# A change to a kernel

A Trainium2 kernel in raw Bass. Each change is traced through the code before it is run; then its result is given, and at the end why.

## The inputs

From the reference program:

~~~python
kernel_name = 'mk_macaron_d1_jaxref_r8_44e826'
~~~

The reference program's inputs, by name, type and shape:

~~~text
L0_attn_x: float32 [1, 2048, 128]
L0_attn_Wq: float32 [128, 128]
L0_attn_bq: float32 [128]
L0_attn_Wk: float32 [128, 128]
L0_attn_bk: float32 [128]
L0_attn_Wv: float32 [128, 128]
L0_attn_bv: float32 [128]
L0_attn_Wo: float32 [128, 128]
L0_attn_bo: float32 [128]
L0_ffn_ln1_w: float32 [128]
L0_ffn_ln2_w: float32 [128]
L0_ffn_wq: float32 [128, 128]
L0_ffn_wk: float32 [128, 64]
L0_ffn_wv: float32 [128, 64]
L0_ffn_wo: float32 [128, 128]
L0_ffn_router_w: float32 [128, 8]
L0_ffn_w_gate: float32 [8, 128, 448]
L0_ffn_w_up: float32 [8, 128, 448]
L0_ffn_w_down: float32 [8, 448, 128]
~~~

## The kernel

This version passes the check below. Parts that the changes do not touch are left out, as marked.

~~~python
import numpy as np
import concourse.bass as bass
from concourse import mybir
# ... lines 4 to 9 stand in the diff
T, D = 2048, 128
TT = T // 128
H, HD = 16, 8
HPG = 4
NG = H // HPG
CH = 512
NC = T // CH
TPC = CH // 128
KROWS = 96
GUARD = 9 * HD
E, M = 8, 448
MC, MR = 4, 112
NLAYER = 3
SCALE = float(1.0 / np.sqrt(np.float32(HD)))
MASKED = -1e30
ONES = float(np.array([0x3F803F80], np.uint32).view(np.float32)[0])
# ... lines 26 to 29 left out
TOPK = 2
NSLOT = (TOPK * T + E * 127) // 128
NK = TOPK * TT
# ... lines 33 to 37 left out
def core_schedule():
# ... lines 39 to 56 left out
    operands = [0.0, 0.0] + [float("inf")] * (NG - 2)
# ... lines 58 to 141 left out
def macaron_kernel(nc, x_in, w5, b4, vecs, wo_w, rope, router, w_gate, w_up, w_down, out):
    def sb(name, shape, dt=F32):
        return nc.alloc_sbuf_tensor(name, shape, dt)
    xs = sb("xs", [128, TT, D])
    x1 = sb("x1", [128, TT, D])
    hT = sb("hT", [128, T])
    qa = sb("qa", [128, 2, HPG, T], BF16)
    ka = sb("ka", [128, 2, HPG, T], BF16)
    vv = sb("vv", [128, TT, H, HD + 1])
    probs = sb("probs", [128, 2, HPG, CH])
    rtab = probs[:, :, :, :].rearrange("p a h t -> p a (h t)")
    onat = sb("onat", [128, TT, D])
    arena = sb("arena", [128, 11 * CH])
    hn = onat
    def tmp(n):
        return arena[:, n * CH:(n + 1) * CH]
    otf = sb("otf", [128, 2, CH])
    rec = sb("rec", [128, 2, CH])
    w5s = otf[:, :, :].rearrange("p a t -> p (a t)")[:, 0:5 * D].rearrange("p (w d) -> p w d", w=5)
    b4s = sb("b4s", [128, 7])
    vbc = sb("vbc", [128, 2, D])
    wos = sb("wos", [128, D + 1])
    rts = sb("rts", [128, E])
    wgs = sb("wgs", [128, E, M])
# ... lines 166 to 175 stand in the diff
    column = sb("column", [128, 128])
# ... lines 177 to 184 stand in the diff
    ones = sb("ones", [128, 128])
    kstep = sb("kstep", [128, TT])
    jstep = sb("jstep", [128, NSLOT])
    before = sb("before", [128, E, E])
    inti = sb("inti", [128, NSLOT + TT + NK + 128], I32)
    rw = sb("rw", [128, NSLOT * E])
    cnt = sb("cnt", [128, 4, E])
    posf = sb("posf", [128, TOPK, TT])
    posi = sb("posi", [128, TOPK, TT], I32)
# ... lines 194 to 198 left out
    revi = sb("revi", [128, E], mybir.dt.int32)
    rev = sb("rev", [128, E])
# ... lines 201 to 205 left out
    m3 = arena[0:16, CH:CH + MD * 3 * 64].bitcast(BF16).rearrange("p (j l t) -> p j l t", j=MD, l=3)
    mr = arena[0:16, 0:128]
    rden = sb("rden", [128, TPC, HPG, 1])
    gw = rec[:, :, :].rearrange("p a (b t e) -> p (a b) t e", t=TT, e=E)
    gs = sb("gs", [128, 6, TT])
    ps = nc.alloc_psum_tensor("ps", [128, 8, CH], F32)
    pflat = probs[:, :, :, :].rearrange("p a h t -> p (a h t)")
    sgb = [pflat[:, i * CH:i * CH + M] for i in (0, 1)]
    acb = [pflat[:, i * CH:i * CH + M] for i in (2, 3)]
    atb = [pflat[0:MR, i * CH:(i + 1) * CH].rearrange("p (c t) -> p c t", c=MC) for i in (4, 5)]
    qsplit = nc.dram_tensor("qsplit", [3, 128, T], BF16, kind="Internal").ap()
    ksplit = nc.dram_tensor("ksplit", [5, 128, T], BF16, kind="Internal").ap()
    guard = nc.dram_tensor("guard", [MD, 3, 16, 128], BF16, kind="Internal").ap()
    tokens = nc.dram_tensor("tokens", [T, D], F32, kind="Internal").ap()
    results = nc.dram_tensor("results", [TOPK * T, D], F32, kind="Internal").ap()
    weights_loaded = nc.alloc_semaphore("weights_loaded")
    sems = []
    def sem(name):
        s = nc.alloc_semaphore(name)
        sems.append(s)
        return s
# ... lines 227 to 229 left out
    pool_s = sem("pool_s")
# ... lines 231 to 265 left out
    output_normalised = sem("output_normalised")
    dve_core_s = sem("dve_core_s")
    dve_router_s = sem("dve_router_s")
    residual_added = sem("residual_added")
    squares_ready = sem("squares_ready")
    squares_done = sem("squares_done")
    root_ready = sem("root_ready")
    h2_ready = sem("h2_ready")
# ... lines 274 to 281 stand in the diff
    places_ready = sem("places_ready")
    slots_ready = sem("slots_ready")
    tokens_stored = sem("tokens_stored")
    tile_turned = sem("tile_turned")
    tile_copied = sem("tile_copied")
    gate_up_ready = sem("gate_up_ready")
    silu_ready = sem("silu_ready")
    act_ready = sem("act_ready")
    act_turned = sem("act_turned")
    act_copied = sem("act_copied")
    down_ready = sem("down_ready")
    out_copied = sem("out_copied")
    tile_loaded = [sem(f"tile_loaded{k}") for k in range(XR)]
    results_stored = [sem(f"results_stored{k}") for k in range(OR)]
# ... lines 296 to 301 stand in the diff
    all_sems = range(min(s.num for s in sems), max(s.num for s in sems) + 1)
    assert len(all_sems) == len(sems)
    chunks, events, _ = core_schedule()
    def group_end(g):
        return HPG * sum(TPC * (c + 1) for gg, c in chunks if gg <= g)
    pbuf = [arena[:, 8 * CH:11 * CH][:, k * 3 * CH // 2:(k + 1) * 3 * CH // 2] for k in (0, 1)]
    pbuf.append(rec[:, :, :].rearrange("p a t -> p (a t)")[:, 0:3 * CH // 2])
    spare = x1[:, :, :].rearrange("p t d -> p (t d)")
# ... lines 310 to 318 left out
    def load_operands(sp, g, cols, done):
        b, heads, rows = g % 2, slice(g * HPG, (g + 1) * HPG), 3 * HD
        for r in range(3):
            for src, at, dst in ((qsplit, 0, qa), (ksplit, r * HD, ka)):
                sp.dma_start(dst[r * rows:(r + 1) * rows, b, :, cols],
                             src.rearrange("l (i h) t -> (l i) h t", h=H)[at:at + rows, heads, cols]
# ... lines 325 to 329 left out
    with nc.Block() as block:
        @block.sync
        def _(sp):
            for c in range(NC):
                rows = slice(TPC * c, TPC * (c + 1))
                sp.dma_start(xs[:, rows, :], x_in[c * CH:(c + 1) * CH, :].rearrange("(t p) d -> p t d", p=128)
# ... lines 336 to 340 left out
        def _(pool):
            pool.memset(key_guard(1), ONES).then_inc(pool_s, 1)
            pool.wait_ge(pool_s, 1)
            n = 1
            for tile, value in ((identf, 0.0), (identb, 0.0), (mask_rows, 0.0)):
                pool.memset(tile[:, :], value).then_inc(pool_s, 1)
                n += 1
# ... lines 348 to 360 stand in the diff
            pool.affine_select(out=below[:, :], in_=below[:, :], compare_op=ALU.is_ge, fill=1.0,
                               base=0, pattern=[[-1, 128]], channel_multiplier=1).then_inc(const_ready, 1)
            pool.affine_select(out=before[:, :, :], in_=before[:, :, :], compare_op=ALU.is_ge, fill=1.0,
                               base=0, pattern=[[-1, E], [1, E]], channel_multiplier=0).then_inc(const_ready, 1)
            pool.tensor_copy(jstep[:, :], inti[:, 0:NSLOT]).then_inc(const_ready, 1)
            pool.tensor_copy(kstep[:, :], inti[:, NSLOT:NSLOT + TT]).then_inc(const_ready, 1)
            for tile in (identf, identb):
                pool.affine_select(out=tile[:, :], in_=tile[:, :], compare_op=ALU.not_equal, fill=1.0,
                                   base=0, pattern=[[-1, 128]], channel_multiplier=1).then_inc(const_ready, 1)
            pool.affine_select(out=mask_rows[:, :], in_=mask_rows[:, :], compare_op=ALU.is_ge, fill=MASKED,
                               base=0, pattern=[[-1, 128]], channel_multiplier=1).then_inc(const_ready, 1)
# ... lines 372 to 376 left out
        def _(dve):
            dve.memset(vv[:, :, :, :], 1.0).then_inc(dve_s, 1)
            dve.memset(key_guard(0), ONES).then_inc(dve_s, 1)
            for c in range(NC):
                dve.wait_ge(chunk_loaded[c], 16)
                for t in range(TPC * c, TPC * (c + 1)):
                    dve.bn_stats(stats[:, t, :], xs[:, t, :]).then_inc(stats_ready, 1)
# ... lines 384 to 388 left out
    with nc.Fori(0, NLAYER) as layer:
        with nc.Block() as block:
            @block.sync
            def _(sp):
                one = bass.ds(layer, 1)
                def load_table(c):
                    sp.dma_start(rtab[:, :, c * CH:(c + 1) * CH],
# ... lines 396 to 399 left out
                sp.dma_start(vbc[:, :, :].rearrange("p v d -> p (v d)"),
                             vecs[one].broadcast_to([128, 2 * D])).then_inc(vectors_loaded, 16)
# ... lines 402 to 419 left out
                bulk = [(rts[:, :], router), (wgs[:, :, :], w_gate.rearrange("e d m -> d e m")),
                        (wus[:, :, :], w_up.rearrange("e d m -> d e m")),
                        (wds[0:MR, :, :, :], w_down.rearrange("e (c p) d -> p e c d", p=MR))]
                for ev in events:
                    if ev[0] == "maxout":
# ... lines 425 to 435 left out
                        elif j == 1:
                            sp.wait_ge(guard_zeroed, 1)
                            load_operands(sp, 1, slice(0, T), group_loaded[1])
                        if BULK <= j < BULK + len(bulk):
                            dst, src = bulk[j - BULK]
                            with sp.If(layer == 0):
                                sp.dma_start(dst, src).then_inc(weights_loaded, 16)
                    elif ev[0] == "reload" and ev[1] + 2 < NG:
                        sp.wait_ge(guard_zeroed, ev[1] + 2)
                        load_operands(sp, ev[1] + 2, slice(0, T), group_loaded[ev[1] + 2])
# ... lines 446 to 450 left out
            def _(dve):
                n = [0]
                def link(ins):
                    n[0] += 1
                    ins.then_inc(dve_s, 1)
                    dve.wait_ge(dve_s, n[0])
                dve.tensor_scalar(rst[:, 0, :], mv[:, :, 1], LN_EPS, None, ALU.add)
                dve.tensor_scalar(rst[:, 1, :], mv[:, :, 1], b4s[:, C_MUL:C_MUL + 1], b4s[:, C_ADD:C_ADD + 1],
                                  ALU.mult, ALU.add).then_inc(variance_ready, 1)
                dve.wait_ge(roots_ready, 1)
                link(dve.reciprocal(rst[:, 0:2, :], rst[:, 2:4, :]))
                def norms(c):
                    for t in range(TPC * c, TPC * (c + 1)):
                        dve.tensor_scalar(hn[:, t, :], xs[:, t, :], mv[:, t, 0:1], rst[:, 1, t:t + 1],
                                          ALU.subtract, ALU.mult).then_inc(normed, 1)
                for c in range(NC):
                    norms(c)
                def remainder(i):
                    rotation, rest = terms(i)
                    dve.wait_ge(part0_ready, i + 1)
                    dve.tensor_tensor(rest, rotation, parts(i)[:, 0, :], ALU.subtract).then_inc(remainder_ready, 1)
                for i in range(2 * NC):
# ... lines 473 to 477 left out
                    for k in (0, 1):
                        dve.wait_ge(projected, 2 * i + k + 1)
                        dve.scalar_tensor_tensor(terms(i)[k], ps[:, 2 + 2 * which + k, :],
                                                 b4s[:, 2 * which + k:2 * which + k + 1], rtab[:, k, c * CH:(c + 1) * CH],
                                                 ALU.add, ALU.mult).then_inc(terms_ready, 1)
# ... lines 483 to 490 left out
                def link(ins):
                    n[0] += 1
                    ins.then_inc(dve_core_s, 1)
                    dve.wait_ge(dve_core_s, n[0])
                for ev in events:
# ... lines 496 to 500 left out
                    if kind == "rowmax":
# ... lines 502 to 504 left out
                        dve.tensor_reduce(mpart[:, j % MD, h0:h0 + some, qt, kc],
                                          ps[:, bank, 0:some * w].rearrange("p (h w) -> p h w", h=some),
                                          axis=AX.X, op=ALU.max).then_inc(filler_used, 1)
                        if final:
# ... lines 509 to 511 left out
                            dve.tensor_reduce(mx[:, j % MD, :], mpart[:, j % MD, :, :, 0:c + 1].rearrange("p h q c -> p (h q) c"), axis=AX.X,
                                              op=ALU.max, negate=True).then_inc(maxima_ready, 1)
                    elif kind == "maxout":
# ... lines 515 to 519 left out
                        dve.tensor_tensor(mr, src, m3[:, j % MD, 0, :], ALU.subtract).then_inc(filler_used, 1)
                        dve.wait_ge(filler_used, mi)
                        link(dve.tensor_copy(m3[:, j % MD, 1, :], mr))
                        dve.tensor_tensor(m3[:, j % MD, 2, :], mr, m3[:, j % MD, 1, :],
                                          ALU.subtract).then_inc(guard_split, 1)
                    elif kind == "normalise":
# ... lines 526 to 528 left out
                        link(dve.reciprocal(rden[:, :, :, :], turned[:, :, :, HD:HD + 1]))
                        dve.tensor_tensor(
                            onat[:, TPC * c:TPC * (c + 1), 32 * g:32 * g + 32].rearrange("p q (h i) -> p q h i", i=HD),
                            turned[:, :, :, 0:HD], rden[:, :, :, :].broadcast_to([128, TPC, HPG, HD]),
                            ALU.mult).then_inc(filler_used, 1)
                        dve.wait_ge(filler_used, mi)
                        dve.engine_nop().then_inc(output_normalised, 1)
                    elif kind == "turn":
                        c = ev[1]
                        dve.tensor_scalar(hT[:, c * CH:(c + 1) * CH], ps[:, bank, :], wos[:, D:D + 1], None,
                                          ALU.add).then_inc(filler_used, 1)
                    elif kind == "project":
                        c = ev[1]
                        rows = slice(TPC * c, TPC * (c + 1))
                        y = rec[:, 0, :].rearrange("p (t d) -> p t d", d=D)
                        dve.tensor_tensor(y, ps[:, bank, :].rearrange("p (t d) -> p t d", d=D),
                                          vbc[:, V_BO:V_BO + 1, :].broadcast_to([128, TPC, D]),
                                          ALU.add).then_inc(filler_used, 1)
# ... lines 547 to 549 left out
                        with dve.If(layer == 1):
                            dve.tensor_tensor(xs[:, rows, :], xs[:, rows, :], y, ALU.add).then_inc(residual_added, 1)
                            dve.wait_ge(residual_added, c + 1)
                            for t in range(TPC * c, TPC * (c + 1)):
                                dve.bn_stats(stats[:, t, :], xs[:, t, :]).then_inc(stats_ready, 1)
# ... lines 555 to 557 left out
                        with dve.If(layer != 1):
                            dve.tensor_tensor(x1[:, rows, :], x1[:, rows, :], y, ALU.add).then_inc(residual_added, 1)
                            dve.wait_ge(residual_added, c + 1)
                            for k in range(TPC):
                                t = TPC * c + k
                                dve.tensor_tensor_reduce(rec[:, 1, k * D:(k + 1) * D], x1[:, t, :], x1[:, t, :],
                                                         1.0, 0.0, ALU.mult, ALU.add, rst[:, 2, t:t + 1]
# ... lines 565 to 567 left out
            def _(pool):
                pool.memset(guard_rows(1), 0.0).then_inc(guard_zeroed, 1)
                pool.wait_ge(guard_zeroed, 1)
                def third(i):
                    pool.wait_ge(part1_ready, i + 1)
                    pool.tensor_tensor(parts(i)[:, 2, :], terms(i)[1], parts(i)[:, 1, :],
                                       ALU.subtract).then_inc(part2_ready, 1)
                for i in range(2 * NC):
                    rotation, other = terms(i)
                    pool.wait_ge(terms_ready, 2 * i + 2)
                    pool.tensor_tensor(rotation, rotation, other, ALU.add).then_inc(rotated, 1)
# ... lines 579 to 586 left out
                for t in range(TT):
                    pool.tensor_scalar(x1[:, t, :], xs[:, t, :], mv[:, t, 0:1], rst[:, 0, t:t + 1],
                                       ALU.subtract, ALU.mult).then_inc(x1_ready, 1)
                for ev in events:
                    if ev[0] == "scores":
                        _, s, j, kt, h = ev
                        if kt >= TPC * chunks[j][1] and h == HPG - 1:
                            pool.wait_ge(probs_ready, HPG * (s + 1))
                            own = probs[:, s % 2, :, 0:128]
                            pool.affine_select(out=own, in_=own, compare_op=ALU.is_ge, fill=0.0, base=0,
                                               pattern=[[0, HPG], [1, 128]], channel_multiplier=-1
# ... lines 598 to 604 left out
            def _(act):
                act.wait_ge(variance_ready, 1)
                act.activation(rst[:, 2:4, :], rst[:, 0:2, :], ACT.Sqrt).then_inc(roots_ready, 1)
                def second(i):
                    act.wait_ge(remainder_ready, i + 1)
                    act.activation(parts(i)[:, 1, :], terms(i)[1], ACT.Copy).then_inc(part1_ready, 1)
                def turned(c):
                    act.wait_ge(tokens_turned, c + 1)
                    act.activation(hT[:, c * CH:(c + 1) * CH], ps[:, c % 2, :], ACT.Copy,
                                   scale=b4s[:, C_LN1:C_LN1 + 1]).then_inc(tokens_copied, 1)
                turned(0)
                for c in range(NC):
                    if c + 1 < NC:
                        turned(c + 1)
                    for i in (2 * c, 2 * c + 1):
# ... lines 620 to 624 left out
                        act.activation(parts(i)[:, 0, :], terms(i)[0], ACT.Copy).then_inc(part0_ready, 1)
                    act.wait_ge(values_projected, c + 1)
                    act.activation(vv[:, TPC * c:TPC * (c + 1), :, 0:HD],
                                   ps[:, 6 + c % 2, :].rearrange("p (t h d) -> p t h d", t=TPC, h=H),
                                   ACT.Copy).then_inc(values_ready, 1)
                second(2 * NC - 2)
                second(2 * NC - 1)
                for ev in events:
                    if ev[0] == "scores":
# ... lines 634 to 640 left out
                        act.activation(probs[:, s % 2, h, 0:n], ps[:, u % SB, 0:n], ACT.Exp,
                                       scale=SCALE).then_inc(probs_ready, 1)
                    elif ev[0] == "evacuate":
# ... lines 644 to 647 left out
                        act.activation(otf[:, j % 2, :], ps[:, 6 + j % 2, :], ACT.Copy).then_inc(output_copied, 1)
            @block.tensor
            def _(pe):
                def turn_tokens(c):
                    for k in range(TPC):
# ... lines 653 to 656 left out
                        ins = pe.transpose(ps[:, c % 2, k * 128:(k + 1) * 128], hn[:, t, :], identf[:, :])
                    ins.then_inc(tokens_turned, 1)
                turn_tokens(0)
                for c in range(NC):
                    pe.wait_ge(tokens_copied, c + 1)
                    for w in range(4):
                        if c:
                            pe.wait_ge(terms_ready, 4 * (c - 1) + w + 1)
                        pe.matmul(ps[:, 2 + w, :], w5s[:, w, :], hT[:, c * CH:(c + 1) * CH],
# ... lines 666 to 670 left out
                    for k in range(TPC):
                        t = TPC * c + k
                        ins = pe.matmul(ps[:, 6 + c % 2, k * 128:(k + 1) * 128], hT[:, t * 128:(t + 1) * 128],
                                        w5s[:, W_V, :], start=True, stop=True)
                    ins.then_inc(values_projected, 1)
# ... lines 676 to 679 left out
                for ev in events:
# ... lines 681 to 686 left out
                    if kind == "rowmax":
# ... lines 688 to 695 left out
                        for k in range(some):
                            dst = ps[:, bank, k * n:(k + 1) * n]
                            ins = pe.matmul(dst, qa[0:KROWS, b, h0 + k, tile * 128:(tile + 1) * 128],
                                            ka[0:KROWS, b, h0 + k, kc * CH:kc * CH + n], start=True, stop=not diag)
                            if diag:
                                ins = pe.matmul(dst[:, n - 128:n], identb[:, :], mask_rows[:, :],
                                                start=False, stop=True)
                        ins.then_inc(filler_ready, 1)
# ... lines 704 to 707 left out
                    elif kind == "normalise":
                        j = ev[1]
                        pe.wait_ge(output_copied, j + 1)
                        for k in range(TPC):
                            ins = pe.transpose(ps[:, bank, k * 128:(k + 1) * 128],
                                               otf[:, j % 2, k * 128:(k + 1) * 128], identf[:, :])
                        ins.then_inc(filler_ready, 1)
                        written = mi
                    elif kind == "turn":
                        c = ev[1]
                        pe.wait_ge(filler_used, written)
                        for k in range(TPC):
                            ins = pe.transpose(ps[:, bank, k * 128:(k + 1) * 128], onat[:, TPC * c + k, :], identf[:, :])
                        ins.then_inc(filler_ready, 1)
                        written = mi
                    elif kind == "project":
                        c = ev[1]
                        pe.wait_ge(filler_used, written)
                        for k in range(TPC):
                            t = TPC * c + k
                            ins = pe.matmul(ps[:, bank, k * 128:(k + 1) * 128], hT[:, t * 128:(t + 1) * 128],
                                            wos[:, 0:D], start=True, stop=True)
                        ins.then_inc(filler_ready, 1)
# ... lines 731 to 745 left out
                    elif kind == "values":
# ... lines 747 to 752 left out
                        if kt == 0 and j >= 2:
                            pe.wait_ge(output_copied, j - 1)
                        for h in range(HPG):
                            ins = pe.matmul(ps[32 * h:32 * h + HD + 1, 6 + j % 2, q0:CH],
                                            vv[:, kt, g * HPG + h, :], probs[:, s % 2, h, 0:CH - q0],
                                            start=kt == 0, stop=kt == TPC * (c + 1) - 1)
                        ins.then_inc(values_weighted, 1)
        with nc.Block() as block:
# ... lines 761 to 766 stand in the diff
                        for k in range(TPC):
                            t = TPC * c + k
# ... lines 769 to 780 stand in the diff
                    pe.matmul(ps[:, 7, TT * E:2 * TT * E], ones[:, :], taken, start=True, stop=True).then_inc(ranks_ready, 1)
                    pe.wait_ge(moves_ready, 1)
# ... lines 783 to 790 stand in the diff
            def _(act):
                with act.If(layer != 1):
                    act.wait_ge(squares_ready, 1)
                    act.activation(rst[:, 2, :], rst[:, 2, :], ACT.Sqrt).then_inc(root_ready, 1)
# ... lines 795 to 802 stand in the diff
                    n = [0]
                    def link(ins):
                        n[0] += 1
                        ins.then_inc(dve_router_s, 1)
                        dve.wait_ge(dve_router_s, n[0])
                    dve.tensor_scalar(rst[:, 2, :], rst[:, 2, :], 1.0 / D, RMS_EPS, ALU.mult, ALU.add).then_inc(squares_ready, 1)
                    dve.wait_ge(root_ready, 1)
                    link(dve.reciprocal(rst[:, 3, :], rst[:, 2, :]))
# ... lines 811 to 842 stand in the diff
                    a, b = tot, 3
                    step = 1
                    while step < TT:
                        dst = gw[:, b, :, :]
                        dve.tensor_copy(dst[:, 0:step, :], a[:, 0:step, :])
                        link(dve.tensor_tensor(dst[:, step:TT, :], a[:, step:TT, :], a[:, 0:TT - step, :], ALU.add))
                        a, b = dst, 10 - b
                        step *= 2
                    total = a[:, TT - 1:TT, :]
                    link(dve.tensor_tensor(gw[:, 6, :, :], a, tot, ALU.subtract))
                    over = rw[:, 0:E * TT].rearrange("p (e k) -> p e k", e=E)
                    link(dve.tensor_tensor(over, total.rearrange("p o e -> p e o").broadcast_to([128, E, TT]),
                                           kstep[:, :].rearrange("p (o k) -> p o k", o=1).broadcast_to([128, E, TT]),
                                           ALU.is_gt))
                    link(dve.tensor_reduce(cnt[:, 0, :], over, axis=AX.X, op=ALU.add))
                    tri = rw[:, 0:E * E].rearrange("p (e f) -> p e f", e=E)
                    link(dve.tensor_tensor(tri, cnt[:, 0:1, :].broadcast_to([128, E, E]), before[:, :, :], ALU.mult))
                    link(dve.tensor_reduce(cnt[:, 1, :], tri, axis=AX.X, op=ALU.add))
                    link(dve.tensor_tensor(cnt[:, 2, :], cnt[:, 0, :], cnt[:, 1, :], ALU.add))
                    past = rw[:, 0:NSLOT * E].rearrange("p (j e) -> p j e", e=E)
                    link(dve.tensor_tensor(past, jstep[:, :].rearrange("p (j o) -> p j o", o=1).broadcast_to([128, NSLOT, E]),
                                           cnt[:, 2:3, :].broadcast_to([128, NSLOT, E]), ALU.is_ge))
                    link(dve.tensor_reduce(etf[:, :], past, axis=AX.X, op=ALU.add))
                    dve.tensor_scalar(eti[:, :], etf[:, :], float(E - 1), None, ALU.min)
                    link(dve.tensor_scalar(cnt[:, 3, :], cnt[:, 1, :], 128.0, None, ALU.mult))
                    link(dve.tensor_tensor(gw[:, 6, :, :], gw[:, 6, :, :], cnt[:, 3:4, :].broadcast_to([128, TT, E]), ALU.add))
                    link(dve.tensor_tensor(gw[:, 6, :, :], gw[:, 6, :, :],
                                           ps[:, 7, 0:TT * E].rearrange("p (t e) -> p t e", e=E), ALU.add))
                    link(dve.tensor_tensor(gw[:, 3, :, :], gw[:, 6, :, :], gw[:, 2, :, :], ALU.mult))
                    link(dve.tensor_tensor(gw[:, 7, :, :], gw[:, 6, :, :], gw[:, 4, :, :], ALU.mult))
                    dve.tensor_reduce(posf[:, 0, :], gw[:, 3, :, :], axis=AX.X, op=ALU.add)
                    link(dve.tensor_reduce(posf[:, 1, :], gw[:, 7, :, :], axis=AX.X, op=ALU.add))
# ... lines 875 to 877 left out
                    link(dve.tensor_scalar(posb[:, 1, :], at, 127, None, ALU.bitwise_and))
                    link(dve.tensor_copy(posr[:, :, :], posb[:, :, :]))
                    def each(a, n):
                        return a.rearrange("p (k o) -> p k o", o=1).broadcast_to([128, NK, n])
                    def place(q):
                        ks = slice(8 * q, 8 * q + 8)
                        dve.tensor_tensor(places[:, ks, :],
                                          posr[:, 1, ks].rearrange("p (k o) -> p k o", o=1).broadcast_to([128, 8, 128]),
                                          column[:, :].rearrange("p (o c) -> p o c", o=1).broadcast_to([128, 8, 128]),
                                          ALU.is_equal).then_inc(places_ready, 1)
                    hit = onat[:, :, :].rearrange("p t d -> p (t d)")[:, 0:NK * NSLOT].rearrange("p (k u) -> p k u", k=NK)
                    link(dve.tensor_tensor(hit, each(posr[:, 0, :], NSLOT),
# ... lines 890 to 905 stand in the diff
                    sp.wait_ge(h2_ready, TT)
                    sp.dma_start(tokens.rearrange("(t p) d -> p t d", p=128), h2).then_inc(tokens_stored, 16)
                    sp.wait_ge(tokens_stored, 16)
        with nc.Block() as block:
            @block.gpsimd
            def _(pool):
                with pool.If(layer != 1):
                    def gather(u):
                        if u >= XR:
                            pool.wait_ge(tile_turned, u - XR + 1)
                        pool.indirect_dma_start(xring[:, u % XR, :], None, tokens,
                                                bass.IndirectOffsetOnAxis(ap=from_row[:, u:u + 1], axis=0)
# ... lines 918 to 920 left out
                    for u in range(NSLOT):
# ... lines 922 to 924 left out
                        pool.indirect_dma_start(results, bass.IndirectOffsetOnAxis(ap=to_row[:, u:u + 1], axis=0),
                                                obuf[:, u % OR, :], None, bounds_check=TOPK * T - 1,
                                                oob_is_err=False).then_inc(results_stored[u % OR], 16)
                    for k in range(XR):
                        pool.wait_ge(tile_loaded[k], 16 * len(range(k, NSLOT, XR)))
                    for k in range(OR):
                        pool.wait_ge(results_stored[k], 16 * len(range(k, NSLOT, OR)))
# ... lines 932 to 938 stand in the diff
                    pool.dma_reset(swdge_sems)
            @block.sync
            def _(sp):
                with sp.If(layer != 1):
                    for k in range(OR):
                        sp.wait_ge(results_stored[k], 16 * len(range(k, NSLOT, OR)))
                    for c in range(NC):
                        rows = slice(c * CH, (c + 1) * CH)
                        sp.dma_start(arena[:, rows].rearrange("p (t d) -> p t d", d=D),
                                     results[rows, :].rearrange("(t p) d -> p t d", p=128)
# ... lines 949 to 955 stand in the diff
            @block.tensor
            def _(pe):
                def turn(u):
                    pe.wait_ge(tile_loaded[u % XR], 16 * (u // XR + 1))
                    if u:
                        pe.wait_ge(tile_copied, u)
                    pe.transpose(ps[:, 7, 0:128], xring[:, u % XR, :], identf[:, :]).then_inc(tile_turned, 1)
                with pe.If(layer != 1):
                    turn(0)
                    experts = []
                    for i in range(NSLOT + 2):
                        if i + 1 < NSLOT:
                            turn(i + 1)
                        if i < NSLOT:
                            expert = pe.value_load(eti[0:1, i:i + 1], min_val=0, max_val=E - 1)
                            experts.append(expert)
                            pe.wait_ge(tile_copied, i + 1)
                            if i >= 2:
                                pe.wait_ge(act_ready, i - 1)
                            for k, w in ((0, wgs), (1, wus)):
                                pe.matmul(ps[:, 2 * (i % 2) + k, 0:M], xt[:, i % 2, :],
                                          w[:, bass.ds(expert, 1), :].rearrange("p o m -> p (o m)"),
                                          start=True, stop=True).then_inc(gate_up_ready, 1)
                        if 1 <= i <= NSLOT:
                            u = i - 1
                            pe.wait_ge(act_ready, u + 1)
                            if u >= 2:
                                pe.wait_ge(act_copied, u - 1)
                            for k in range(MC):
                                ins = pe.transpose(ps[0:MR, 4 + u % 2, k * 128:(k + 1) * 128],
                                                   acb[u % 2][:, k * MR:(k + 1) * MR], identf[:, :])
                            ins.then_inc(act_turned, 1)
                        if i >= 2:
# ... lines 989 to 992 left out
                            for k in range(MC):
                                ins = pe.matmul(ps[:, 6, 0:D], atb[u % 2][:, k, :],
                                                wds[0:MR, bass.ds(experts[u], 1), k, :].rearrange("p o d -> p (o d)"),
                                                start=k == 0, stop=k == MC - 1)
                            ins.then_inc(down_ready, 1)
            @block.scalar
            def _(act):
                def copy_turned(u):
# ... lines 1001 to 1003 left out
                    act.activation(xt[:, u % 2, :], ps[:, 7, 0:128], ACT.Copy).then_inc(tile_copied, 1)
                with act.If(layer != 1):
                    copy_turned(0)
                    for i in range(NSLOT + 1):
                        if i + 1 < NSLOT:
                            copy_turned(i + 1)
                        if i < NSLOT:
                            act.wait_ge(gate_up_ready, 2 * i + 1)
                            if i >= 2:
                                act.wait_ge(act_ready, i - 1)
                            act.activation(sgb[i % 2], ps[:, 2 * (i % 2), 0:M], ACT.Silu).then_inc(silu_ready, 1)
                        if i:
                            u = i - 1
                            act.wait_ge(act_turned, u + 1)
                            if u >= 2:
                                act.wait_ge(down_ready, u - 1)
                            act.activation(atb[u % 2], ps[0:MR, 4 + u % 2, :].rearrange("p (c t) -> p c t", c=MC),
                                           ACT.Copy).then_inc(act_copied, 1)
                    for k in range(OR):
                        act.wait_ge(results_stored[k], 16 * len(range(k, NSLOT, OR)))
                    for c in range(NC):
                        rows = slice(T + c * CH, T + (c + 1) * CH)
# ... lines 1026 to 1031 stand in the diff
                    for c in range(NC):
                        rows = slice(TPC * c, TPC * (c + 1))
                        dve.scalar_tensor_tensor(x1[:, rows, :], x1[:, rows, :], 0.5, xs[:, rows, :],
                                                 ALU.mult, ALU.add).then_inc(halved, 1)
                    for i in range(NSLOT + 2):
                        if i < NSLOT:
                            dve.wait_ge(silu_ready, i + 1)
# ... lines 1039 to 1046 stand in the diff
                            if u >= OR:
                                dve.wait_ge(results_stored[u % OR], 16 * (u // OR))
                            dve.tensor_copy(obuf[:, u % OR, :], ps[:, 6, 0:D]).then_inc(out_copied, 1)
# ... lines 1050 to 1060 stand in the diff
                        for t in range(TPC * c, TPC * (c + 1)):
                            dve.bn_aggr(mv[:, t, :], stats[:, t, :]).then_inc(squares_done, 1)
                    dve.wait_ge(squares_done, 2 * TT)
        nc.all_engine_barrier(sems_to_clear=all_sems)
def rotary_tables():
    i = np.arange(HD // 2, dtype=np.float32)
    pos = np.arange(T, dtype=np.float32)
    ffn = pos[:, None] * (np.float32(1.0) / np.float32(10000.0) ** (2 * i / np.float32(HD)))[None, :]
    att = pos[:, None] * (np.float32(10000.0) ** (np.float32(-2.0) * i / np.float32(HD)))[None, :]
    tabs = []
    for angle, sign in ((ffn, -1.0), (att, 1.0), (ffn, -1.0)):
        angle = angle.astype(np.float32)
        cos, sin = np.cos(angle), np.sin(angle)
        c8 = np.concatenate([cos, cos], 1).T
        s8 = np.concatenate([np.float32(sign) * sin, sin], 1).T
        tabs.append(np.stack([np.repeat(c8, H, 0), np.repeat(s8, H, 0)], 1))
    return np.ascontiguousarray(np.stack(tabs).astype(np.float32))
def kernel(**inputs):
# ... lines 1079 to 1085 left out
    def heads(w):
        return np.repeat(w.reshape(D, -1, HD), rep, axis=1).reshape(D, H * HD)
    fq, fk, fv = v[f + "wq"], heads(v[f + "wk"]), heads(v[f + "wv"])
    ffn5 = np.stack([fq, fq[:, other_half], fk, fk[:, other_half], fv], 1)
    aq, ak, av = v[a + "Wq"].T, v[a + "Wk"].T, v[a + "Wv"].T
    att5 = np.stack([aq, aq, ak, ak, av], 1)
    zero, one = np.zeros(D, np.float32), np.ones(D, np.float32)
# ... lines 1093 to 1098 left out
    wo_f, wo_a = v[f + "wo"], v[a + "Wo"].T
    by_dim = np.arange(H * HD).reshape(H, HD).T.reshape(-1)
# ... lines 1101 to 1103 left out
    arrays = {
        "x_in": v[a + "x"].reshape(T, D),
# ... lines 1106 to 1108 left out
        "wo_w": np.stack([np.concatenate([w, b.reshape(D, 1)], 1)
# ... lines 1110 to 1119 left out
    out = nc.dram_tensor("out", (T, D), F32, kind="ExternalOutput").ap()
    macaron_kernel(nc, *args, out)
    r = run(nc, [arrays], core_ids=[0])
    return r.results[0]["out"].reshape(1, T, D)
~~~

## The check

Each version is built for the chip and then run in the instruction-level simulator with its race detector on. The run must end, and the outputs must be finite and agree with the reference within bounds. A version can fail by a data race, a semaphore race, a deadlock, NaN or inf, wrong values, a read of memory that it has not written, or a refusal by the build. The simulator fills memory that was never written with NaN and refuses most reads of bytes that still belong to an earlier tile. The race detector takes semaphore waits and drains, with what follows from them, as order. Queue order serves between TensorE's matmuls and transposes, except in the row-tile case below; on another engine it does not order a compute instruction's write after an earlier compute instruction's read, whatever the distance. It also counts as data races, when nothing orders them, two engines on one PSUM bank and 32-partition quadrant, reads included; two matmuls from different row tiles of one tiling mode into one bank and quadrant; and two Pool instructions in which different Q7 cores both read or both write the same 16 partitions, the cores being counted from each operand's start partition. A wait on an engine's compute instruction covers its earlier compute instructions. Most reads of SBUF or PSUM bytes last written under another tensor's name are refused, padding included.

## Change 1, to the kernel above

~~~diff
--- before.py
+++ after.py
@@ -4,6 +4,7 @@
 F32 = mybir.dt.float32
 BF16 = mybir.dt.bfloat16
 I32 = mybir.dt.int32
+F16 = mybir.dt.float16
 ALU = mybir.AluOpType
 ACT = mybir.ActivationFunctionType
 AX = mybir.AxisListType
@@ -166,10 +167,10 @@
     wus = sb("wus", [128, E, M])
     wds = sb("wds", [128, E, MC, D])
     h2 = arena[:, 0:T].rearrange("p (t d) -> p t d", d=D)
-    moves = arena[:, T:T + NK * 2 * NSLOT].rearrange("p (k s u) -> p k s u", k=NK, s=2)
-    xr0 = T + NK * 2 * NSLOT
+    moves = arena[:, T:T + NK * NSLOT // 2].bitcast(F16).rearrange("p (k u) -> p k u", k=NK)
+    xr0 = T + NK * NSLOT // 2
     xring = arena[:, xr0:xr0 + XR * D].rearrange("p (b c) -> p b c", b=XR)
-    places = probs[:, :, :, :].rearrange("p a h t -> p (a h t)").rearrange("p (k c) -> p k c", k=NK)
+    places = rtab[:, 0, :].bitcast(F16).rearrange("p (k c) -> p k c", k=NK)
     xt = hT[:, 0:2 * 128].rearrange("p (b t) -> p b t", b=2)
     obuf = hT[:, 256:256 + OR * D].rearrange("p (b d) -> p b d", b=OR)
     number = sb("number", [128, TOPK, TT])
@@ -177,8 +178,7 @@
     top_w = sb("top_w", [128, TOPK, TT])
     posr = sb("posr", [128, 2, NK])
     posb = sb("posb", [128, 2, NK], I32)
-    slot_w = sb("slot_w", [128, NSLOT])
-    slot_f = sb("slot_f", [128, NSLOT])
+    slot_f = sb("slot_f", [128, 4, NSLOT])
     to_row = sb("to_row", [128, NSLOT], I32)
     from_row = sb("from_row", [128, NSLOT], I32)
     below = sb("below", [128, 128])
@@ -274,8 +274,8 @@
     h2_turned = sem("h2_turned")
     h2_copied = sem("h2_copied")
     logits_ready = sem("logits_ready")
-    logits_shifted = sem("logits_shifted")
-    logits_exp = sem("logits_exp")
+    gap_ready = sem("gap_ready")
+    gap_exp = sem("gap_exp")
     taken_ready = sem("taken_ready")
     ranks_ready = sem("ranks_ready")
     moves_ready = sem("moves_ready")
@@ -296,6 +296,7 @@
     results_loaded = [sem(f"results_loaded{c}") for c in range(NC)]
     seconds_loaded = [sem(f"seconds_loaded{c}") for c in range(NC)]
     halved = sem("halved")
+    firsts_weighted = sem("firsts_weighted")
     output_stored = sem("output_stored")
     sum_ready = sem("sum_ready")
     swdge_sems = range(tile_loaded[0].num, results_stored[-1].num + 1)
@@ -348,13 +349,14 @@
             pool.iota(revi[:, :], pattern=[[-1, E]], base=E, channel_multiplier=0).then_inc(pool_s, 1)
             pool.iota(inti[:, 0:NSLOT], pattern=[[1, NSLOT]], base=0, channel_multiplier=0).then_inc(pool_s, 1)
             pool.iota(inti[:, NSLOT:NSLOT + TT], pattern=[[128, TT]], base=0, channel_multiplier=0).then_inc(pool_s, 1)
-            pool.iota(inti[:, NSLOT + TT:NSLOT + TT + NK], pattern=[[T, TOPK], [128, TT]], base=-TOPK * T,
-                      channel_multiplier=1).then_inc(pool_s, 1)
+            pool.iota(inti[:, NSLOT + TT:NSLOT + 2 * TT], pattern=[[128, TT]], base=1, channel_multiplier=1).then_inc(pool_s, 1)
+            pool.iota(inti[:, NSLOT + 2 * TT:NSLOT + 3 * TT], pattern=[[-128, TT]], base=-1,
+                      channel_multiplier=-1).then_inc(pool_s, 1)
             pool.iota(inti[:, NSLOT + TT + NK:], pattern=[[1, 128]], base=0, channel_multiplier=0).then_inc(pool_s, 1)
             pool.memset(below[:, :], 0.0).then_inc(pool_s, 1)
             pool.memset(ones[:, :], 1.0).then_inc(pool_s, 1)
             pool.memset(before[:, :, :], 0.0).then_inc(pool_s, 1)
-            pool.wait_ge(pool_s, n + 8)
+            pool.wait_ge(pool_s, n + 9)
             pool.tensor_copy(number[:, :, :].rearrange("p k t -> p (k t)"),
                              inti[:, NSLOT + TT:NSLOT + TT + NK]).then_inc(const_ready, 1)
             pool.tensor_copy(column[:, :], inti[:, NSLOT + TT + NK:]).then_inc(const_ready, 1)
@@ -761,6 +763,13 @@
             @block.tensor
             def _(pe):
                 with pe.If(layer != 1):
+                    def logits(c):
+                        pe.wait_ge(h2_copied, c + 1)
+                        for t in range(TPC * c, TPC * (c + 1)):
+                            ins = pe.matmul(ps[:, 6, t * E:(t + 1) * E], hT[:, t * 128:(t + 1) * 128], rts[:, :],
+                                            start=True, stop=True)
+                        ins.then_inc(logits_ready, 1)
+                    pe.wait_ge(weights_loaded, 64)
                     for c in range(NC):
                         if c >= 2:
                             pe.wait_ge(h2_copied, c - 1)
@@ -769,12 +778,9 @@
                             pe.wait_ge(h2_ready, t + 1)
                             ins = pe.transpose(ps[:, 4 + c % 2, k * 128:(k + 1) * 128], h2[:, t, :], identf[:, :])
                         ins.then_inc(h2_turned, 1)
-                    pe.wait_ge(weights_loaded, 64)
-                    for t in range(TT):
-                        pe.wait_ge(h2_copied, t // TPC + 1)
-                        ins = pe.matmul(ps[:, 6, t * E:(t + 1) * E], hT[:, t * 128:(t + 1) * 128], rts[:, :],
-                                        start=True, stop=True)
-                    ins.then_inc(logits_ready, 1)
+                        if c:
+                            logits(c - 1)
+                    logits(NC - 1)
                     pe.wait_ge(taken_ready, 1)
                     taken = gw[:, 5, :, :].rearrange("p t e -> p (t e)")
                     pe.matmul(ps[:, 7, 0:TT * E], below[:, :], taken, start=True, stop=True)
@@ -783,8 +789,7 @@
                     for q in range(NK // 8):
                         pe.wait_ge(places_ready, q + 1)
                         for k in range(8 * q, 8 * q + 8):
-                            ins = pe.matmul(ps[:, 4, 0:2 * NSLOT], places[:, k, :],
-                                            moves[:, k, :, :].rearrange("p s u -> p (s u)"),
+                            ins = pe.matmul(ps[:, 4, 0:NSLOT], places[:, k, :], moves[:, k, :],
                                             start=k == 0, stop=k == NK - 1)
                     ins.then_inc(slots_ready, 1)
             @block.scalar
@@ -795,8 +800,8 @@
                     for c in range(NC):
                         act.wait_ge(h2_turned, c + 1)
                         act.activation(hT[:, c * CH:(c + 1) * CH], ps[:, 4 + c % 2, :], ACT.Copy).then_inc(h2_copied, 1)
-                    act.wait_ge(logits_shifted, 1)
-                    act.activation(gw[:, 0, :, :], gw[:, 0, :, :], ACT.Exp).then_inc(logits_exp, 1)
+                    act.wait_ge(gap_ready, 1)
+                    act.activation(gs[:, 0, :], gs[:, 5, :], ACT.Exp).then_inc(gap_exp, 1)
             @block.vector
             def _(dve):
                 with dve.If(layer != 1):
@@ -811,32 +816,23 @@
                     for t in range(TT):
                         dve.scalar_tensor_tensor(h2[:, t, :], x1[:, t, :], rst[:, 3, t:t + 1], vbc[:, V_LN2, :],
                                                  ALU.mult, ALU.mult).then_inc(h2_ready, 1)
-                    dve.wait_ge(logits_ready, 1)
+                    dve.wait_ge(logits_ready, NC)
                     lg = ps[:, 6, 0:TT * E].rearrange("p (t e) -> p t e", e=E)
                     shape = [128, TT, E]
                     def wide(k):
                         return gs[:, k, :].rearrange("p (t o) -> p t o", o=1).broadcast_to(shape)
                     revb = rev[:, :].rearrange("p (o e) -> p o e", o=1).broadcast_to(shape)
-                    link(dve.tensor_reduce(gs[:, 0, :], lg, axis=AX.X, op=ALU.max))
-                    dve.tensor_tensor(gw[:, 0, :, :], lg, wide(0), ALU.subtract).then_inc(logits_shifted, 1)
-                    dve.wait_ge(logits_exp, 1)
-                    link(dve.tensor_reduce(gs[:, 1, :], gw[:, 0, :, :], axis=AX.X, op=ALU.add))
-                    link(dve.reciprocal(gs[:, 0, :], gs[:, 1, :]))
-                    link(dve.tensor_tensor(gw[:, 1, :, :], gw[:, 0, :, :], wide(0), ALU.mult))
                     def pick(src, dst, peak, at):
                         link(dve.tensor_reduce(gs[:, peak, :], src, axis=AX.X, op=ALU.max))
                         link(dve.tensor_tensor(gw[:, 7, :, :], src, wide(peak), ALU.is_equal))
                         link(dve.tensor_tensor(gw[:, 7, :, :], gw[:, 7, :, :], revb, ALU.mult))
                         link(dve.tensor_reduce(gs[:, at, :], gw[:, 7, :, :], axis=AX.X, op=ALU.max))
                         link(dve.tensor_tensor(dst, revb, wide(at), ALU.is_equal))
-                    pick(gw[:, 1, :, :], gw[:, 2, :, :], 2, 3)
-                    link(dve.scalar_tensor_tensor(gw[:, 3, :, :], gw[:, 2, :, :], -2.0, gw[:, 1, :, :], ALU.mult, ALU.add))
+                    pick(lg, gw[:, 2, :, :], 2, 3)
+                    link(dve.scalar_tensor_tensor(gw[:, 3, :, :], gw[:, 2, :, :], MASKED, lg, ALU.mult, ALU.add))
                     pick(gw[:, 3, :, :], gw[:, 4, :, :], 4, 3)
                     dve.tensor_tensor(gw[:, 5, :, :], gw[:, 2, :, :], gw[:, 4, :, :], ALU.add).then_inc(taken_ready, 1)
-                    link(dve.tensor_tensor(gs[:, 5, :], gs[:, 2, :], gs[:, 4, :], ALU.add))
-                    link(dve.reciprocal(gs[:, 0, :], gs[:, 5, :]))
-                    for k in range(TOPK):
-                        dve.scalar_tensor_tensor(top_w[:, k, :], gs[:, 2 + 2 * k, :], 0.5, gs[:, 0, :], ALU.mult, ALU.mult)
+                    dve.tensor_tensor(gs[:, 5, :], gs[:, 4, :], gs[:, 2, :], ALU.subtract).then_inc(gap_ready, 1)
                     dve.wait_ge(ranks_ready, 1)
                     tot = gw[:, 0, :, :]
                     link(dve.tensor_copy(tot, ps[:, 7, TT * E:2 * TT * E].rearrange("p (t e) -> p t e", e=E)))
@@ -890,16 +886,25 @@
                                            jstep[:, :].rearrange("p (o u) -> p o u", o=1).broadcast_to([128, NK, NSLOT]),
                                            ALU.is_equal))
                     place(0)
-                    dve.tensor_tensor(moves[:, :, 0, :], hit, each(number[:, :, :].rearrange("p k t -> p (k t)"), NSLOT), ALU.mult)
-                    dve.tensor_tensor(moves[:, :, 1, :], hit, each(top_w[:, :, :].rearrange("p k t -> p (k t)"), NSLOT),
+                    dve.tensor_tensor(moves, hit, each(number[:, :, :].rearrange("p k t -> p (k t)"), NSLOT),
                                       ALU.mult).then_inc(moves_ready, 1)
                     for q in range(1, NK // 8):
                         place(q)
+                    dve.wait_ge(gap_exp, 1)
+                    link(dve.tensor_scalar(gs[:, 1, :], gs[:, 0, :], 1.0, None, ALU.add))
+                    link(dve.reciprocal(gs[:, 2, :], gs[:, 1, :]))
+                    dve.tensor_scalar(top_w[:, 0, :], gs[:, 2, :], 0.5, None, ALU.mult)
+                    dve.scalar_tensor_tensor(top_w[:, 1, :], gs[:, 2, :], 0.5, gs[:, 0, :], ALU.mult, ALU.mult)
                     dve.wait_ge(slots_ready, 1)
-                    dve.tensor_copy(slot_w[:, :], ps[:, 4, NSLOT:2 * NSLOT])
-                    link(dve.tensor_scalar(slot_f[:, :], ps[:, 4, 0:NSLOT], float(TOPK * T), None, ALU.add))
-                    link(dve.tensor_copy(to_row[:, :], slot_f[:, :]))
-                    link(dve.tensor_scalar(from_row[:, :], to_row[:, :], T - 1, None, ALU.bitwise_and))
+                    found = ps[:, 4, 0:NSLOT]
+                    link(dve.tensor_copy(slot_f[:, 0, :], found))
+                    link(dve.scalar_tensor_tensor(slot_f[:, 1, :], slot_f[:, 0, :], -1.0, slot_f[:, 0, :], ALU.mult, ALU.max))
+                    dve.tensor_scalar(from_row[:, :], slot_f[:, 1, :], -1.0, 0.0, ALU.add, ALU.max)
+                    dve.tensor_scalar(slot_f[:, 2, :], slot_f[:, 0, :], 0.0, float(T), ALU.is_lt, ALU.mult)
+                    link(dve.tensor_scalar(slot_f[:, 3, :], slot_f[:, 0, :], 0.0, float(TOPK * T + 1), ALU.is_equal, ALU.mult))
+                    link(dve.tensor_tensor(slot_f[:, 2, :], slot_f[:, 2, :], slot_f[:, 1, :], ALU.add))
+                    link(dve.scalar_tensor_tensor(slot_f[:, 1, :], slot_f[:, 2, :], -1.0, slot_f[:, 3, :], ALU.add, ALU.add))
+                    dve.tensor_scalar(to_row[:, :], slot_f[:, 1, :], 0.0, None, ALU.max)
             @block.sync
             def _(sp):
                 with sp.If(layer != 1):
@@ -932,7 +937,7 @@
                     pool.wait_ge(halved, NC)
                     for c in range(NC):
                         rows = slice(TPC * c, TPC * (c + 1))
-                        pool.wait_ge(results_loaded[c], 16)
+                        pool.wait_ge(firsts_weighted, TPC * (c + 1))
                         pool.tensor_tensor(x1[:, rows, :], x1[:, rows, :],
                                            arena[:, c * CH:(c + 1) * CH].rearrange("p (t d) -> p t d", d=D),
                                            ALU.add).then_inc(sum_ready, 1)
@@ -949,7 +954,7 @@
                                      ).then_inc(results_loaded[c], 16)
                 with sp.If(layer == NLAYER - 1):
                     for c in range(NC):
-                        sp.wait_ge(residual_added, NC + c + 1)
+                        sp.wait_ge(residual_added, NC + TPC * (c + 1))
                         sp.dma_start(out[c * CH:(c + 1) * CH, :].rearrange("(t p) d -> p t d", p=128),
                                      xs[:, TPC * c:TPC * (c + 1), :]).then_inc(output_stored, 16)
                     sp.wait_ge(output_stored, 16 * NC)
@@ -1026,6 +1031,10 @@
                         act.dma_start(arena[:, rows].rearrange("p (t d) -> p t d", d=D),
                                       results[rows, :].rearrange("(t p) d -> p t d", p=128)
                                       ).then_inc(seconds_loaded[c], 16)
+                    for t in range(TT):
+                        act.wait_ge(results_loaded[t // TPC], 16)
+                        act.activation(arena[:, t * D:(t + 1) * D], arena[:, t * D:(t + 1) * D], ACT.Copy,
+                                       scale=top_w[:, 0, t:t + 1]).then_inc(firsts_weighted, 1)
             @block.vector
             def _(dve):
                 with dve.If(layer != 1):
@@ -1039,8 +1048,8 @@
                             dve.wait_ge(gate_up_ready, 2 * i + 2)
                             if i >= 2:
                                 dve.wait_ge(act_turned, i - 1)
-                            dve.scalar_tensor_tensor(acb[i % 2], sgb[i % 2], slot_w[:, i:i + 1],
-                                                     ps[:, 2 * (i % 2) + 1, 0:M], ALU.mult, ALU.mult).then_inc(act_ready, 1)
+                            dve.tensor_tensor(acb[i % 2], sgb[i % 2], ps[:, 2 * (i % 2) + 1, 0:M],
+                                              ALU.mult).then_inc(act_ready, 1)
                         if i >= 2:
                             u = i - 2
                             dve.wait_ge(down_ready, u + 1)
@@ -1050,11 +1059,11 @@
                     for c in range(NC):
                         rows = slice(TPC * c, TPC * (c + 1))
                         dve.wait_ge(seconds_loaded[c], 16)
-                        dve.wait_ge(sum_ready, c + 1)
-                        dve.tensor_tensor(xs[:, rows, :], x1[:, rows, :],
-                                          arena[:, T + c * CH:T + (c + 1) * CH].rearrange("p (t d) -> p t d", d=D),
-                                          ALU.add).then_inc(residual_added, 1)
-                        dve.wait_ge(residual_added, NC + c + 1)
+                        for t in range(TPC * c, TPC * (c + 1)):
+                            dve.wait_ge(sum_ready, c + 1)
+                            dve.scalar_tensor_tensor(xs[:, t, :], arena[:, T + t * D:T + (t + 1) * D], top_w[:, 1, t:t + 1],
+                                                     x1[:, t, :], ALU.mult, ALU.add).then_inc(residual_added, 1)
+                        dve.wait_ge(residual_added, NC + TPC * (c + 1))
                         for t in range(TPC * c, TPC * (c + 1)):
                             dve.bn_stats(stats[:, t, :], xs[:, t, :]).then_inc(stats_ready, 1)
                         dve.wait_ge(stats_ready, TPC * (c + 1))
~~~

### Trace

1. The diff in order:
- F16 alias.
- `moves` becomes f16 of shape [128, NK, NSLOT] at arena column T, and `xr0` moves down.
- `places` becomes f16 in `rtab[:, 0, :]`.
- `slot_w` goes, and `slot_f` gains four rows.
- `logits_shifted`/`logits_exp` become `gap_ready`/`gap_exp`; `firsts_weighted` is new.
- One iota becomes two, and the wait becomes `n + 9`.
- PE: logits per chunk into bank 6, `weights_loaded` wait moved up, slot matmul NSLOT wide in bank 4.
- ScalarE: Exp on `gs`.
- VectorE: picks read logits directly, new weights, new decode of `to_row`/`from_row`.
- Pool waits `firsts_weighted`; SP waits `NC + TPC * (c + 1)`.
- ScalarE weights first results; VectorE drops `slot_w` and weights second results per tile.

2. Sizes. NSLOT = (4096 + 1016)//128 = 39 and NK = 32. `moves` needs 32·39 = 1248 f16, which is 624 f32 columns, arena 2048 to 2672. `places` needs 32·128 = 4096 f16, exactly the 2048 f32 columns of `rtab[:, 0, :]`. Each `moves[:, k, :]` starts 78 bytes after the last, a multiple of two, which the Trainium skill accepts for 2-byte operands. `xring` formerly started at 4544 and fitted below 5632; at 2672 it fits with room.

3. Does the lowered `xring` collide with the second results? These land in arena 2048 to 4096, over both `moves` and `xring`. The load is issued by ScalarE after `act.wait_ge(results_stored[k], ...)` for all slots. A stored result follows `out_copied`, which VectorE raises after `down_ready`, and that matmul follows every `turn(u)` on PE; each turn waited for its gather through `tile_loaded`. The scatter's own wait is among left-out lines, but its buffer use is unchanged. `moves` was read in the previous Block and the slot result was waited for. No access remains open.

4. Constants. The iotas shown are revi, two old ones, two new ones and the column one: six, plus three memsets, nine. The old list had five plus three, eight, matching `n + 8`. The two new iotas fill columns NSLOT+TT to NSLOT+3TT, equal to NSLOT+TT+NK since NK = 2TT. Values are 1..2048 and -1..-2048. Are they exact in f16? Its significand holds integers to 2048, so the largest value just fits. Each slot receives at most one non-zero product with a 0/1 weight, and PSUM holds fp32.

5. PE logits. c = 0: transposes to bank 4. c = 1: bank 5, then `logits(0)` waits `h2_copied` 1. c = 2: waits `h2_copied` 1 before reusing bank 4, then `logits(1)` waits 2. c = 3: waits 2, then `logits(2)` waits 3. Finally `logits(3)` waits 4. VectorE waits `logits_ready` for NC = 4, so no bank-6 read overlaps a write. The four bulk loads give `weights_loaded` 64 in layer 0, in the earlier Block; the semaphore is outside `sems` and keeps its value. Bank 4 is rewritten by slot matmuls only after ScalarE's copies have been waited for.

6. Top-two selection. `pick(lg, ...)` takes one PSUM input per instruction, and so does the `MASKED` step: a legal operand count. Masked entries become about -1e30, finite. Softmax is monotone, so the order holds. gap = l2 - l1 ≤ 0; Exp gives e; weights 0.5/(1+e) and 0.5e/(1+e) equal half the normalised pair. `gs[:, 5, :]` reads rows linked earlier; `gap_ready` covers it, and `gap_exp` orders the later overwrite of row 2. ScalarE writes `gs[:, 0, :]`, then VectorE reads it after the wait.

7. Slot decode by cases. First choice of token r: found = r+1; absolute value r+1; `from_row` r; `to_row` r. Second choice: found = -(r+1); `from_row` r; row 2 = 2048 + r+1; `to_row` 2048 + r. Empty: `from_row` max(-1, 0) = 0; row 3 = 4097; `to_row` 4096, beyond the bounds check 4095 and skipped. Hazard: `slot_f[:, 1, :]` is overwritten after `from_row` reads it. The following row-3 instruction is linked, and its wait covers earlier VectorE instructions. Row 2 before the add closes the same way.

8. `to_row` is last and has no `link`, while the Pool queue uses it in the next Block. Is it finished? The sequence ends at `with nc.Block()`, and gathers already read `from_row` with no semaphore, so the Block boundary must order engines. The barrier code is not printed; all-engine barriers here are described as drain plus wait, which would cover the tail instruction. It remains the least visible ordering.

9. Weighted first results. SP loads `results` into arena 0..2047; ScalarE waits `results_loaded[t // TPC]` at 16, scales tile t by `top_w[:, 0, t:t + 1]`, increments. Row (t p) is token 128t+p, the same index as the number table. Pool waits 4, 8, 12, 16 for c = 0..3, which all arrive. ScalarE depends only on DMAs and stored results, so no cycle arises. The per-partition scale operand is legal in SBUF.

10. Second results. c = 0: `seconds_loaded[0]`, `sum_ready` 1, four writes to `xs`, wait NC+4 = 8; c = 3: wait 20. The attention phase gives 4 and sixteen tiles give 16. SP waits the same values in the last layer. Earlier `xs` reads by the halving are covered: Pool waited `halved` NC before `sum_ready`. The inputs all start at partition 0.

11. The activation product. `acb` is now `sgb` times one PSUM operand, under the old `silu_ready`, `gate_up_ready` and `act_turned` waits. Down-projection is linear, so weighting afterwards is equivalent. `firsts_weighted` is made by `sem`, hence cleared, and lies outside `swdge_sems`.

12. Every count, value and hazard followed closes. The riskiest new access is the second-result load over `xring`, closed by the `results_stored` waits; the unlinked `to_row` rests on the Block boundary. A pass is forecast.

Verdict before the run: it passes the check (chance of passing: 85 in 100).

### Result

The version passed the check. It also gave the right result on a Trainium2 chip.

## Why change 1 passed

A near version failed with a data race:

~~~text
RaceCondition: Single-core race (core 0)
WRITE(results) without proper synchronization with prior op WRITE(results) that updates results_stored0 to 16, but this WRITE only waited on results_stored0 >= 0. Both are SDMA packets (numbered per (queue, engine) ring, over the whole run, in the order their producers registered them): prior is packets on SWDGE queue 0 (qPoolDynamic) engines 0,1,2,3,4,5,6,7,8,9,10,11,12,13,14,15 (#7 on engine 0); current is packets on SWDGE queue 0 (qPoolDynamic) engines 0,1,2,3,4,5,6,7,8,9,10,11,12,13,14,15 (#9 on engine 0): the two DMAs spray these bytes over their engines differently (or the simulator does [cut]
[cut]
~~~

From that version to this one:

~~~diff
--- before.py
+++ after.py
@@ -898,10 +898,12 @@
                     dve.wait_ge(slots_ready, 1)
                     found = ps[:, 4, 0:NSLOT]
-                    dve.tensor_scalar(slot_f[:, 1, :], found, 0.0, float(T), ALU.is_lt, ALU.mult)
-                    link(dve.tensor_scalar(slot_f[:, 0, :], found, 0.0, -1.0, ALU.max, ALU.add))
-                    dve.tensor_scalar(from_row[:, :], slot_f[:, 0, :], 0.0, None, ALU.max)
-                    link(dve.tensor_scalar(slot_f[:, 2, :], found, 0.0, float(TOPK * T + 1), ALU.is_equal, ALU.mult))
-                    link(dve.tensor_tensor(slot_f[:, 3, :], slot_f[:, 1, :], slot_f[:, 2, :], ALU.add))
-                    link(dve.tensor_tensor(to_row[:, :], slot_f[:, 3, :], slot_f[:, 0, :], ALU.add))
+                    link(dve.tensor_copy(slot_f[:, 0, :], found))
+                    link(dve.scalar_tensor_tensor(slot_f[:, 1, :], slot_f[:, 0, :], -1.0, slot_f[:, 0, :], ALU.mult, ALU.max))
+                    dve.tensor_scalar(from_row[:, :], slot_f[:, 1, :], -1.0, 0.0, ALU.add, ALU.max)
+                    dve.tensor_scalar(slot_f[:, 2, :], slot_f[:, 0, :], 0.0, float(T), ALU.is_lt, ALU.mult)
+                    link(dve.tensor_scalar(slot_f[:, 3, :], slot_f[:, 0, :], 0.0, float(TOPK * T + 1), ALU.is_equal, ALU.mult))
+                    link(dve.tensor_tensor(slot_f[:, 2, :], slot_f[:, 2, :], slot_f[:, 1, :], ALU.add))
+                    link(dve.scalar_tensor_tensor(slot_f[:, 1, :], slot_f[:, 2, :], -1.0, slot_f[:, 3, :], ALU.add, ALU.add))
+                    dve.tensor_scalar(to_row[:, :], slot_f[:, 1, :], 0.0, None, ALU.max)
             @block.sync
             def _(sp):
~~~

The place that could most easily break is the decode of each slot's signed token code into `to_row`. The codes are r+1 for a first choice, -(r+1) for a second and 0 for an empty slot.

The passing version first takes the absolute value, `slot_f[:, 0, :], -1.0, slot_f[:, 0, :], ALU.mult, ALU.max`. A second choice of token r therefore gets `from_row` r and `to_row` 2048 + r. Each real pair has its own row of `results`, and an empty slot gets 4096, past `bounds_check=TOPK * T - 1`.

The near version clamped the code with `found, 0.0, -1.0, ALU.max, ALU.add`. Every negative code became -1, so every second choice got `to_row` 2048 - 1 = 2047 and `from_row` 0. Scatters from different slots then wrote the same row of `results`.

The message reports that: WRITE(results) against an earlier WRITE(results), with `results_stored0` waited only to 0. The message names no row, but by the code 2047 is the only row within the bounds check that repeats. With distinct rows, scatters in flight together need no mutual order. The passing run, whose rows are distinct and whose scatter waits are unchanged, bears this out; the Trainium skill says that nothing at all orders DMAs across the 16 engines.

The trace in hindsight. Step 7 decided it: its three cases give `from_row` r with `to_row` r or 2048 + r, and 4096 for an empty slot. It stopped short of saying that distinct rows are what keep the scatters from racing.

Step 8's doubt about the unlinked `to_row` rested on Block code that is not printed; the pass settles it for the checker, and the correct chip run shows no harm there.

Step 3 rested partly on left-out scatter waits. Recounted and right: NSLOT 39, `moves` 624 columns, `xring` from 2672, nine Pool increments, `residual_added` NC+4 to 20.

To carry over. When a change re-encodes the indices of an indirect scatter, decode every sign and the empty case by hand, and check that rows written by scatters left unordered stay distinct.
